# A change to a kernel

A Trainium2 kernel in raw Bass. Each change is traced through the code before it is run; then its result is given, and at the end why.

## The inputs

From the reference program:

~~~python
kernel_name = 'mk_conv_attn_hybrid_d2_conv_nchw256_r4_57004c'
~~~

The reference program's inputs, by name, type and shape:

~~~text
x: float32 [8, 64, 56, 56]
L0_conv_weight: float32 [64, 576]
L1_attn_Wq: float32 [64, 64]
L1_attn_bq: float32 [64]
L1_attn_Wk: float32 [64, 64]
L1_attn_bk: float32 [64]
L1_attn_Wv: float32 [64, 64]
L1_attn_bv: float32 [64]
L1_ffn_gate_w: float32 [64, 16]
L1_ffn_gate_b: float32 [16]
L1_ffn_w1: float32 [16, 64, 128]
L1_ffn_w2: float32 [16, 64, 128]
L1_ffn_w3: float32 [16, 128, 64]
~~~

## The kernel

This version passes the check below. Parts that the changes do not touch are left out, as marked.

~~~python
import concourse.bass as bass
from concourse import mybir
from contextlib import ExitStack
f32 = mybir.dt.float32
f32r = mybir.dt.float32r
i32 = mybir.dt.int32
u32 = mybir.dt.uint32
ALU = mybir.AluOpType
ACT = mybir.ActivationFunctionType
AX = mybir.AxisListType
BATCHES, CHANNELS, SIDE = 8, 64, 56
TOKENS = SIDE * SIDE
ROWS = 8
CHUNK = ROWS * SIDE
CHUNKS = TOKENS // CHUNK
ALL = BATCHES * CHUNKS
TILE = 112
PER = CHUNK // TILE
TILES = TOKENS // TILE
PAD = SIDE + 2
TAPS = 9
EXPERTS, HIDDEN, TOP = 16, 128, 2
SLOTS = 128
SORTED_MOST = TOP * TOKENS // SLOTS + EXPERTS - 1
# ... lines 25 to 45 stand in the diff
class Link:
    def __init__(self, engine, sem, start):
        self.engine, self.sem, self.start, self.count = engine, sem, start, 0
    def __call__(self, instruction, apart=False):
        instruction.then_inc(self.sem, 1)
        self.count += 1
        (wait_apart if apart else type(self.engine).wait_ge)(self.engine, self.sem, ONE + self.start + self.count)
class At:
    def __init__(self, u, c):
        self.u, self.c, self.static = u, c, isinstance(c, int)
        self.n = CHUNKS * u + c
        self.attends = 0 <= u < BATCHES
        self.ahead = self.attends and not (u == BATCHES - 1 and self.static and c == CHUNKS - 1)
        self.next_u = u + 1 if self.static and c == CHUNKS - 1 else u
        self.next_c = 0 if self.static and c == CHUNKS - 1 else c + 1
    def index(self, stage):
        first = CHUNKS * self.u - LAG[stage] + (self.c if self.static else 1)
        last = first if self.static else first + CHUNKS - 3
        if last < 0:
            return 0
        if first >= ALL:
            return ALL
        return CHUNKS * self.u - LAG[stage] + self.c
    def active(self, stage):
        if stage == "held":
            return self.attends
        if stage == "stats":
            return 0 <= self.u + 2 < BATCHES
        first = CHUNKS * self.u - LAG[stage] + (self.c if self.static else 1)
        return 0 <= first < ALL
    def batch(self, stage):
        return (CHUNKS * self.u - LAG[stage] + (self.c if self.static else 1)) // CHUNKS
    def chunk(self, stage):
        return self.index(stage) - CHUNKS * self.batch(stage)
# ... lines 80 to 88 left out
def build(nc, x, conv_w, wq, bq, wk, bk, wv, bv, gate_w, gate_b, w1, w2, w3, out):
    def scratch(name, shape):
        return nc.dram_tensor(name, shape, f32, kind="Internal").ap()
    sorted_x = [scratch(f"sorted_x{p}", (SORTED_TILES * SLOTS, CHANNELS)) for p in range(2)]
# ... lines 93 to 97 left out
    with ctx:
        def sb(name, shape, dt=f32):
            return ctx.enter_context(nc.sbuf_tensor(name, shape, dt))
        def pb(name, shape, dt=f32):
            return ctx.enter_context(nc.psum_tensor(name, shape, dt))
        ident = sb("ident", [128, 128])
        pair_mean = sb("pair_mean", [128, 128])
        before = sb("before", [TILE, TILE])
        ones = sb("ones", [TILE, TILE])
        minus_half = sb("minus_half", [128, PER])
# ... lines 108 to 130 left out
        xg_lo = sb("xg_lo", [128, ROWS + 2, PAD], f32r)
        x_conv = sb("x_conv", [CHANNELS, CHUNK])
# ... lines 133 to 139 stand in the diff
        xn_lo = sb("xn_lo", [128, CHUNK], f32r)
        qk_f = sb("qk_f", [128, 2, CHUNK])
# ... lines 142 to 154 left out
        t_now = sb("t_now", [TILE, PER, CHANNELS])
        xn2 = sb("xn2", [TILE, TILES, CHANNELS])
# ... lines 157 to 164 left out
        gates = sb("gates", [TILE, 4, 2, TILES])
# ... lines 166 to 181 left out
        fx = sb("fx", [SLOTS, SLICE, 2, CHANNELS])
# ... lines 183 to 186 left out
        hid = sb("hid", [SLOTS, 2, HIDDEN])
        hidT = sb("hidT", [HIDDEN, 2 * SLOTS])
# ... lines 189 to 195 left out
        ps_m = [pb(f"ps_m{i}", [128, 512]) for i in range(2)]
        ps_o = pb("ps_o", [128, 512])
        ps_x = pb("ps_x", [128, 512])
        ps_y = pb("ps_y", [128, 512])
        ps_z = pb("ps_z", [128, 512])
        started = ctx.enter_context(nc.semaphore("started"))
        names = """weights_in w12_in w_twice wt_done wt_ready w_link bq_ready consts pool_chain
            w12_link w12_ready x_st_in stats_done gn_link gn_mean_ready gn_mean_done gn_dev_ready gn_var_done
            gn_var_ready gn_rstd_ready gn_scale_ready xh_in xg_ready xg_hi_ready xg_lo_ready border_ready
            conv_done xconv_ready tt_done tok_ready ln_link ln_var ln_rstd xn_ready xt_done v_ready xn_hi_ready
# ... lines 206 to 214 stand in the diff
        block = ctx.enter_context(nc.Block())
        def cols(c):
            return bass.ds(c * CHUNK, CHUNK)
        def tiles(c):
            return bass.ds(c * PER, PER)
# ... lines 220 to 226 left out
        def _(sp):
            sp.wait_ge(started, 1)
            for half in range(2):
                rows = slice(64 * half, 64 * half + 64)
                sp.dma_start(raw_w[rows, 0:TAPS * CHANNELS], conv_w).then_inc(s["weights_in"], 16)
                for m, w in enumerate((wq, wk, wv)):
                    to = (TAPS + m) * CHANNELS
                    sp.dma_start(raw_w[rows, to:to + CHANNELS], w).then_inc(s["weights_in"], 16)
                sp.dma_start(bq_raw[rows, :], bq.rearrange("(c a) -> c a", a=1)).then_inc(s["weights_in"], 16)
                sp.dma_start(bk_s[rows, :], bk.rearrange("(c a) -> c a", a=1)).then_inc(s["weights_in"], 16)
            sp.dma_start(w_out[CHANNELS:VCOLS, 0:CHANNELS], bv.rearrange("(a c) -> a c", a=1)).then_inc(s["weights_in"], 16)
            sp.dma_start(gate_bb[:], gate_b.rearrange("(a c) -> a c", a=1).partition_broadcast(TILE)
                         .rearrange("p a c -> p (a c)")).then_inc(s["weights_in"], 16)
            sp.dma_start(gate_s[:], gate_w).then_inc(s["weights_in"], 16)
            sp.dma_start(w3s[:], w3.rearrange("e h c -> h e c")).then_inc(s["weights_in"], 16)
            def load_halo(b, c, first, rows, count):
                wait_apart(sp, s["xconv_ready"], ONE + count)
                for half in range(2):
# ... lines 245 to 250 stand in the diff
                    wait_apart(sp, s["stats_done"], ONE + n)
                    for half in range(2):
                        sp.dma_start(x_st[64 * half:64 * half + 64, :], x_v[at.u + 2, :, cols(at.c)])\
                            .then_inc(s["x_st_in"], 16)
                if at.active("combine"):
                    k = at.index("combine")
                    wait_apart(sp, s["c_ready"], ONE + k)
                    sp.dma_start(tc[:].rearrange("p a c -> p (a c)"),
                                 kept[bass.ds(k, 1)].rearrange("a p c -> (a p) c")).then_inc(s["tc_in"], 16)
                if at.u == -2 and at.static and at.c == CHUNKS - 1:
                    load_halo(0, 0, 0, slice(1, ROWS + 2), 0)
                if at.u == -1:
                    for pair in [at.c, at.c + 1] if at.static and at.c == CHUNKS - 1 else [at.c]:
                        wait_apart(sp, s["w12_ready"], ONE + pair)
                        for half in range(2):
                            for m, w in enumerate((w1, w2)):
                                sp.dma_start((th, up)[m][64 * half:64 * half + 64],
                                             w[bass.ds(pair * 2, 2)].rearrange("e c h -> c e h")).then_inc(s["w12_in"], 16)
                if at.active("post"):
                    r = at.index("post")
                    wait_apart(sp, s["o_used"], ONE + r + 1)
                    sp.dma_start(kept[bass.ds(r, 1)].rearrange("a p c -> (a p) c"),
                                 t_now[:].rearrange("p a c -> p (a c)")).then_inc(s["t_out_dma"], 16)
                if at.active("pre") and following is not None:
                    b, c, rows = following
                    load_halo(b, c, c * ROWS - 1 if rows.start == 0 else 0, rows, at.index("pre") + 1)
                if at.active("combine"):
# ... lines 278 to 283 stand in the diff
                    if at.batch("experts") >= 2:
# ... lines 285 to 300 stand in the diff
                    body(At(u, 0))
                    break
                body(At(u, 0), (u + 1, 1, everything))
                with sp.Fori(1, CHUNKS - 2) as c:
# ... lines 305 to 308 left out
            sp.wait_ge(s["stored"], ONE + 16 * ALL)
        @block.gpsimd
        def _(pool):
# ... lines 312 to 345 left out
            for p in range(2):
                for c in range(CHUNKS):
                    g.dma_start(sorted_x[p][c * SLICE * SLOTS:(c + 1) * SLICE * SLOTS]
                                .rearrange("(t p) c -> p t c", p=SLOTS), fy[:]).then_inc((s["scattered"], s["gathered"])[p], 16)
            pool.wait_ge(s["scattered"], ZEROS + 0)
            pool.wait_ge(s["gathered"], ZEROS + 0)
            def scatter(at):
                m, b = at.index("scatter"), at.batch("scatter")
# ... lines 354 to 360 stand in the diff
                for j in range(PER):
                    for k in range(TOP):
                        g.indirect_dma_start(
                            out=sorted_x[b % 2], out_offset=bass.IndirectOffsetOnAxis(ap=slot_to[:, k, j:j + 1], axis=0),
                            in_=row_now[:, j, :], in_offset=None).then_inc(s["scattered"], 16)
            def gather(at):
# ... lines 367 to 369 left out
                g.tensor_copy(slot_of[:], slot[:, b % 4, :, tiles(at.chunk("combine"))]).then_inc(s["slot_of_ready"], 1)
                wait_apart(pool, s["slot_of_ready"], ONE + k + 1)
                for j in range(PER):
                    for m, got in enumerate((got1, got2)):
                        g.indirect_dma_start(
                            out=got[:, j, :], out_offset=None, in_=sorted_y[b % 2],
                            in_offset=bass.IndirectOffsetOnAxis(ap=slot_of[:, m, j:j + 1], axis=0)).then_inc(s["gathered"], 16)
            def norm1(at):
                wait_apart(pool, s["ln_var"], ONE + at.index("pre") + 1)
# ... lines 379 to 390 stand in the diff
            iterations(pool, body)
        @block.scalar
        def _(act):
# ... lines 394 to 398 left out
            def normed(at):
                n, rows = at.index("pre"), halo(at)
                act.wait_ge(s["gn_scale_ready"], ONE + at.batch("pre") + 1)
# ... lines 402 to 405 left out
            def hold(at):
                wait_apart(act, s["o_used"], ONE + at.n)
                a.activation(tok_held[:], tok[:, tiles(at.c), :], ACT.Copy).then_inc(s["held"], 1)
            def tokens(at):
                n = at.index("pre")
                if at.attends:
                    act.wait_ge(s["held"], ONE + at.n + 1)
# ... lines 413 to 416 left out
            def turned(at):
# ... lines 418 to 420 left out
                a.activation(xn_hi[:], ps_y[:, 0:CHUNK], ACT.Copy).then_inc(s["xn_hi_ready"], 1)
                a.activation(v_s[at.batch("pre") % 2][:, tiles(at.c), 0:CHANNELS], xn[:, :, 0, :], ACT.Copy)\
                    .then_inc(s["v_ready"], 1)
            def query(at):
# ... lines 425 to 429 left out
            def key(at):
# ... lines 431 to 435 left out
            def turned2(at):
                r = at.index("post")
# ... lines 438 to 449 stand in the diff
                a.activation(out_s[:], ps_y[0:CHANNELS, 0:CHUNK], ACT.Copy).then_inc(s["out_ready"], 1)
            def expert(at, name, pair):
                f = at.index("experts") * PAIRS + pair
                if name == "fx":
                    act.wait_ge(s["fx_t_done"], ONE + f + 1)
                    act.wait_ge(s["h_done"], ONE + f)
                    a.activation(fx_hi[:], ps_z[:, 0:2 * SLOTS], ACT.Copy).then_inc(s["fx_hi_ready"], 1)
                elif name == "hidden":
                    act.wait_ge(s["h_done"], ONE + f + 1)
                    act.wait_ge(s["hid_ready"], ONE + f)
                    a.activation(th[:], ps_x[:].rearrange("p (t m h) -> p t m h", t=2, m=2)[:, :, 0, :],
                                 ACT.Tanh, scale=0.5).then_inc(s["th_ready"], 1)
# ... lines 462 to 477 stand in the diff
                a.activation(q_max[:], q_a[:, bass.ds(n % 2, 1), :].rearrange("p a c -> p (a c)").bitcast(f32), ACT.Copy)\
                    .then_inc(s["qmax_ready"], 1)
# ... lines 480 to 483 left out
            def body(at):
                if at.active("post"):
                    act.wait_ge(s["pv_done"], ONE + at.index("post") * TILES + TILES)
                    act.wait_ge(s["outp_done"], ONE + at.index("post"))
                    a.activation(z_s[:], ps_o[0:VCOLS, 0:CHUNK], ACT.Copy).then_inc(s["z_ready"], 1)
                for i in range(TILES):
                    if at.attends:
                        act.wait_ge(s["s_done"], ONE + at.n * TILES + (i + 1))
                        a.activation(prob[i % 4][:], ps_s[i % 2][0:TILE, 0:CHUNK], ACT.Exp).then_inc(s["p_ready"], 1)
# ... lines 493 to 499 stand in the diff
                        next_queries(at.n + 1)
                    if i == TILES - 1 and at.ahead:
                        next_shift(at.n + 1)
                if at.u == -1 and at.static and at.c == CHUNKS - 1:
# ... lines 504 to 507 left out
        def _(dve):
# ... lines 509 to 513 left out
            twice = xg_f[:].rearrange("p h w -> p (h w)")[:, 0:512]
            hi = k_a[0][:, 0:512]
            for g in range(3):
# ... lines 517 to 523 left out
                to = wT[:, 4 * g:4 * g + many, :].rearrange("p a b -> p (a b)")
                v.tensor_copy(to[0:64, :], ps_x[0:64, 0:128 * many])
                v.tensor_copy(hi[64:128, 0:128 * many], ps_x[64:128, 0:128 * many]).then_inc(s["w_link"], 1)
# ... lines 527 to 533 left out
            def expert_weights(pair, keys):
                dve.wait_ge(s["w12_in"], ONE + (pair + 1) * 4 * 16)
                dve.wait_ge(s["k_ready"], ONE + keys)
                for m, raw in enumerate((th, up)):
                    to = w12[:, bass.ds(pair * 2, 2), m * HIDDEN:(m + 1) * HIDDEN]
# ... lines 539 to 541 left out
                    dve.wait_ge(s["w12_link"], ONE + pair * 3 + 2 * m + 1)
                    last = v.tensor_tensor(to[64:128], raw[64:128], hi[64:128].bitcast(f32), ALU.subtract)
                    if m == 0:
                        last.then_inc(s["w12_link"], 1)
# ... lines 546 to 552 stand in the diff
                                     ALU.subtract))
                link(v.tensor_tensor(ln_q[:], ln_c[:], ln_c[:], ALU.mult))
# ... lines 555 to 561 stand in the diff
                v.bn_stats(gn_stats[:, bass.ds(at.c, 1), :].rearrange("p a b -> p (a b)"), x_st[:]).then_inc(s["stats_done"], 1)
                if not (at.static and at.c == CHUNKS - 1):
# ... lines 564 to 578 left out
            def normed(at):
                n, rows = at.index("pre"), halo(at)
# ... lines 581 to 583 left out
                v.tensor_copy(xg_hi[inner], xg_f[:, rows, :]).then_inc(s["xg_hi_ready"], 1)
# ... lines 585 to 592 left out
            def conv(at):
# ... lines 594 to 596 left out
                v.tensor_tensor(x_conv[:], ps_z[0:CHANNELS, 0:CHUNK],
                                xh[0:CHANNELS, 1:ROWS + 1, :].rearrange("p h w -> p (h w)"), ALU.add)\
                    .then_inc(s["xconv_ready"], 1)
# ... lines 600 to 606 stand in the diff
                                ln_s[:, 3, :].unsqueeze(2).unsqueeze(3).to_broadcast([TILE, PER, 2, CHANNELS]),
                                ALU.mult).then_inc(s["xn_ready"], 1)
            def turned(at):
                n = at.index("pre")
                dve.wait_ge(s["xn_hi_ready"], ONE + n + 1)
                v.tensor_tensor(xn_lo[:], ps_y[:, 0:CHUNK], xn_hi[:].bitcast(f32), ALU.subtract).then_inc(s["xn_lo_ready"], 1)
            def query(at):
                n, to = at.index("pre"), q_hl
# ... lines 615 to 620 left out
            def key(at):
# ... lines 622 to 630 left out
            def next_queries(n, c):
# ... lines 632 to 634 left out
                here = bass.ds(n % 2, 1)
# ... lines 636 to 638 left out
                v.tensor_copy(flat(q_a[64:128, here, :]), q_hl[0:64, cols(c)].bitcast(f32)).then_inc(s["qa_ready"], 1)
            def reduces(n, which):
                for m in which:
                    dve.wait_ge(s["max_done"], ONE + n * TILES + (m + 1))
                    v.tensor_reduce(max_part[:, m // CHUNKS, m % CHUNKS:m % CHUNKS + 1],
                                    ps_m[m % 2][0:TILE, 0:CHUNK], AX.X, ALU.max).then_inc(s["max_red"], 1)
            def max_total(n):
                dve.wait_ge(s["max_red"], ONE + (n + 1) * TILES)
                dve.wait_ge(s["shiftT_done"], ONE + n)
                v.tensor_reduce(max_neg[:], max_part[:], AX.X, ALU.max, negate=True).then_inc(s["maxneg_ready"], 1)
            def attended(at):
# ... lines 650 to 652 left out
                dve.wait_ge(s["held"], ONE + r + 1)
# ... lines 654 to 662 left out
            def rows(at):
                m = at.index("scatter")
                dve.wait_ge(s["scattered"], ZEROS + m * (16 * TOP * PER))
                v.tensor_copy(row_now[:], xn2[:, tiles(at.chunk("scatter")), :]).then_inc(s["row_ready"], 1)
# ... lines 667 to 681 stand in the diff
                wait_apart(dve, s["logit_used"], ONE + r + 1)
                for j in range(PER):
                    last = v.max(top8[:, j, :], logit[:, j, :])
                link(last, True)
                for j in range(PER):
                    last = v.max_index(top8_i[:, j, :], top8[:, j, :], logit[:, j, :])
                v.tensor_tensor(gate_d[:], top8[:, :, 1], top8[:, :, 0], ALU.subtract).then_inc(s["gate_d_ready"], 1)
                link(last)
                link(v.tensor_copy(top_f[:], top8_i[:, :, 0:TOP]))
                for m, pick in enumerate((pick1, pick2)):
                    last = v.tensor_tensor(pick[:, :, here].rearrange("p e t -> p t e"),
# ... lines 693 to 698 stand in the diff
                v.tensor_tensor(gates[:, b % 4, 1, here], gate_e[:], gates[:, b % 4, 0, here], ALU.mult)\
                    .then_inc(s["gate_ready"], 1)
            flat3 = lambda t: t[:].rearrange("p e t -> p (e t)")
# ... lines 702 to 707 stand in the diff
            def route_rank(b, link):
                link(v.tensor_tensor_scan(flat3(upto), not_first[:], flat3(in_tile), 0.0, ALU.mult, ALU.add))
                link(v.tensor_scalar(total_i[:], upto[:, :, TILES - 1], float(SLOTS - 1), None, ALU.add))
# ... lines 711 to 714 left out
            def route_runs(b, link):
# ... lines 716 to 720 left out
            def route_start(b, link):
                link(v.tensor_tensor(upto[:], upto[:], run_start[:].unsqueeze(2).to_broadcast([TILE, EXPERTS, TILES]), ALU.add))
            def route_slot(b, link, m):
                link(v.tensor_tensor(picks[:], (pick1, pick2)[m][:], upto[:], ALU.mult))
                link(v.tensor_reduce(slot_f[:, m, :], picks[:].rearrange("p e t -> p t e"), AX.X, ALU.add))
            def route_slots(b, link):
                v.tensor_copy(slot[:, b % 4, :, :], slot_f[:]).then_inc(s["slots_ready"], 1)
                dve.wait_ge(s["slots_ready"], ONE + b + 1)
            def route_experts(b, link, part):
                share = SORTED_TILES // 5
                these = slice(part * share, (part + 1) * share)
                ended = flat3(picks)[:, 0:share * EXPERTS].rearrange("p (j e) -> p j e", e=EXPERTS)
                link(v.tensor_tensor(ended, run_end[:].unsqueeze(1).to_broadcast([TILE, share, EXPERTS]),
                                     tile_f[:, these].unsqueeze(2).to_broadcast([TILE, share, EXPERTS]), ALU.is_le))
                link(v.tensor_reduce(tile_expert_f[:, these], ended, AX.X, ALU.add))
# ... lines 736 to 744 stand in the diff
                if name == "fx":
                    dve.wait_ge(s["fx_hi_ready"], ONE + f + 1)
                    v.tensor_tensor(fx_lo[:], ps_z[:, 0:2 * SLOTS], fx_hi[:].bitcast(f32), ALU.subtract)\
                        .then_inc(s["fx_lo_ready"], 1)
                elif name == "hidden":
                    dve.wait_ge(s["th_ready"], ONE + f + 1)
                    both = ps_x[:].rearrange("p (t m h) -> p t m h", t=2, m=2)
                    v.scalar_tensor_tensor(out=up[:], in0=th[:], scalar=1.0, in1=both[:, :, 0, :],
                                           op0=ALU.add, op1=ALU.mult).then_inc(s["f_link"], 1)
                    dve.wait_ge(s["f_link"], ONE + f + 1)
                    dve.wait_ge(s["ht_done"], ONE + f)
                    v.tensor_tensor(hid[:], up[:], both[:, :, 1, :], ALU.mult).then_inc(s["hid_ready"], 1)
            def combine(at):
                k, b = at.index("combine"), at.batch("combine")
                dve.wait_ge(s["gathered"], ZEROS + (k + 1) * (16 * TOP * PER))
                dve.wait_ge(s["tc_in"], ONE + (k + 1) * 16)
                link = Link(dve, s["c_link"], k * 2)
                for m, got in enumerate((got1, got2)):
                    last = v.tensor_tensor(got[:], got[:], gates[:, b % 4, m, tiles(at.chunk("combine"))].unsqueeze(2)
                                           .to_broadcast([TILE, PER, CHANNELS]), ALU.mult)
                link(last)
                link(v.tensor_tensor(got1[:], got1[:], got2[:], ALU.add))
# ... lines 767 to 773 stand in the diff
                b = at.batch("post")
                done = 0
                link = Link(dve, s["rt_link"], b * 22)
                for i in range(TILES):
                    if at.ahead:
                        reach = max_reach(i)
                        reduces(at.n + 1, range(done, reach))
                        done = reach
# ... lines 782 to 791 stand in the diff
                    if i == NEXT_QUERIES and at.ahead:
                        next_queries(at.n + 1, at.next_c)
# ... lines 794 to 805 left out
        def _(pe):
# ... lines 807 to 809 left out
            twice = xg_f[:].rearrange("p h w -> p (h w)")
# ... lines 811 to 818 left out
            def maxima(n, u, which):
                for m in which:
                    if m == 0:
                        pe.wait_ge(s["qmax_ready"], ONE + n + 1)
                    if m >= 2:
                        pe.wait_ge(s["max_red"], ONE + n * TILES + (m - 1))
# ... lines 825 to 853 left out
            class Bank:
                def __init__(self):
                    self.readers = []
                def take(self, *readers):
# ... lines 858 to 864 stand in the diff
                pe.wait_ge(s["xg_lo_ready"], ONE + n + 1)
                for k in range(TAPS):
                    for part in (xg_hi, xg_lo):
# ... lines 868 to 870 left out
            def tokens(at):
# ... lines 872 to 878 left out
            def turned(at):
# ... lines 880 to 890 left out
            def attended(at):
# ... lines 892 to 898 left out
            def turned2(at):
                r = at.index("post")
                bank_y.take(("r_t_ready", r + 1))
                wait_apart(pe, s["r_xn_ready"], ONE + r + 1)
                for j in range(PER):
                    last = t.transpose(ps_y[0:CHANNELS, j * TILE:(j + 1) * TILE], xn2_now[:, j, :], ident[0:TILE, 0:TILE])
                last.then_inc(s["r_t_done"], 1)
            def gate(at):
                r = at.index("post")
                bank_y.take(("logit_used", r + 1))
                for j in range(PER):
# ... lines 910 to 916 stand in the diff
                for j in range(PER):
                    last = t.transpose(ps_y[0:CHANNELS, j * TILE:(j + 1) * TILE], t_out[:, j, :], ident[0:TILE, 0:TILE])
                last.then_inc(s["c_t_done"], 1)
            def stats(at):
# ... lines 921 to 929 left out
            def route_total(b):
                bank_y.take(("total_ready", b + 1))
                pe.wait_ge(s["picks_ready"], ONE + b + 1)
                t.matmul(ps_y[0:TILE, 0:EXPERTS * TILES], ones[:], flat_picks, start=True, stop=True).then_inc(s["total_done"], 1)
            def route_rank(b):
                bank_y.take(("rank_ready", b + 1))
                t.matmul(ps_y[0:TILE, 0:EXPERTS * TILES], before[:], flat_picks, start=True, stop=True).then_inc(s["rank_done"], 1)
            picked = {}
# ... lines 938 to 945 stand in the diff
                        last = t.transpose(ps_z[:, j * SLOTS:(j + 1) * SLOTS],
                                           fx[:, 2 * pair + j, :, :].rearrange("p a b -> p (a b)"), ident[:])
                    last.then_inc(s["fx_t_done"], 1)
                    picked[pair] = [pe.value_load(
                        tile_expert[0:1, at.batch("experts") % 4,
                                    bass.ds(at.chunk("experts") * SLICE + 2 * pair + j, 1)],
                        min_val=0, max_val=EXPERTS - 1) for j in range(2)]
                elif name == "hidden":
                    bank_x.take(("hid_ready", f + 1))
                    pe.wait_ge(s["fx_lo_ready"], ONE + f + 1)
                    for j in range(2):
                        for part in (fx_hi, fx_lo):
                            last = t.matmul(ps_x[:, j * 2 * HIDDEN:(j + 1) * 2 * HIDDEN], part[:, j * SLOTS:(j + 1) * SLOTS],
                                            w12[:, bass.ds(picked[pair][j], 1), :].rearrange("p a b -> p (a b)"),
# ... lines 960 to 986 stand in the diff
                     ("gn_var_ready", min(max(at.u + 2, 0), BATCHES))]
                routes = at.static and at.c == 0 and at.active("post")
                done = 0
                for i in range(TILES):
# ... lines 991 to 994 left out
                    if at.ahead:
                        reach = max_reach(i)
                        maxima(at.n + 1, at.next_u, range(done, reach))
                        done = reach
# ... lines 999 to 1010 stand in the diff
                    shift(at.n + 1)
                if at.attends:
                    weigh(at, TILES - 1)
                if at.u == -1 and at.static and at.c == CHUNKS - 1:
                    maxima(0, 0, range(TILES))
                    bank_y.take()
                    shift(0)
# ... lines 1018 to 1024 stand in the diff
    import numpy as np
# ... lines 1026 to 1036 left out
~~~

## The check

Each version is built for the chip and then run in the instruction-level simulator with its race detector on. The run must end, and the outputs must be finite and agree with the reference within bounds. A version can fail by a data race, a semaphore race, a deadlock, NaN or inf, wrong values, a read of memory that it has not written, or a refusal by the build. The simulator fills memory that was never written with NaN and refuses most reads of bytes that still belong to an earlier tile.

## Change 1, to the kernel above

~~~diff
--- before.py
+++ after.py
@@ -25,21 +25,22 @@
 SLICE = -(-SORTED_MOST // CHUNKS)
 PAIRS = SLICE // 2
 SORTED_TILES = SLICE * CHUNKS
+FX_PARTS = ((0, 3), (3, PAIRS))
 VCOLS = CHANNELS + 1
 GN_EPS, LN_EPS = 1e-5, 1e-5
 ONE = 1
 ZEROS = 16 * CHUNKS
 assert SLICE % 2 == 0 and TOKENS % CHUNK == 0
 LAG = {"pre": -CHUNKS, "post": 1, "scatter": 1 + CHUNKS, "experts": 1 + 2 * CHUNKS, "combine": 1 + 3 * CHUNKS}
-STEPS = [(0, "scatter", "scatter"), (0, "pre", "normed"), (1, "post", "attended"), (2, "pre", "conv"),
-         (2, "held", "hold"), (3, "pre", "tokens"), (4, "pre", "norm1"), (5, "pre", "turned"), (6, "pre", "query"), (7, "pre", "key"),
-         (7, "combine", "gather"), (7, "scatter", "rows"), (8, "post", "norm2"), (9, "post", "turned2"), (10, "post", "gate"),
-         (15, "combine", "combine"), (18, "stats", "stats")]
-EXPERT_STEPS = [(1 + 5 * g, "fx", g) for g in range(PAIRS)] + [(2 + 5 * g, "hidden", g) for g in range(PAIRS)] + \
-               [(4 + 5 * g, "turn", g) for g in range(PAIRS)] + [(6 + 5 * g, "down", g) for g in range(PAIRS)]
-EXPERT_STEPS.sort(key=lambda x: (x[0], {"down": 0, "fx": 1, "hidden": 2, "turn": 3}[x[1]]))
-NEXT_QUERIES = 9
-MAX_FROM, MAX_TO = 11, 26
+STEPS = [(0, "pre", "normed"), (1, "post", "attended"), (2, "post", "norm2"), (2, "held", "hold"),
+         (3, "scatter", "rows"), (3, "pre", "conv"), (4, "post", "apply2"), (5, "pre", "tokens"),
+         (6, "post", "turned2"), (7, "pre", "norm1"), (8, "post", "gate"), (9, "post", "gate_exp"),
+         (9, "pre", "apply1"), (10, "post", "gates"), (10, "pre", "turned"), (12, "pre", "query"), (13, "pre", "key"),
+         (18, "combine", "combine"), (19, "combine", "combined"), (21, "stats", "stats")]
+EXPERT_STEPS = sorted((at + 5 * g, order, name, g) for g in range(PAIRS)
+                      for at, order, name in ((0, 1, "fx"), (2, 3, "hidden"), (5, 0, "turn"), (7, 2, "down")))
+NEXT_QUERIES = 11
+MAX_FROM, MAX_TO = 13, 27
 def wait_apart(engine, sem, value):
     engine.wait_ge(sem, value)
     engine.nop(nofuse=True)
@@ -133,7 +134,9 @@
         tok = sb("tok", [TILE, TILES, CHANNELS])
         tok_held = sb("tok_held", [TILE, PER, CHANNELS])
         ln_s = sb("ln_s", [TILE, 4, PER])
+        ln2_s = sb("ln2_s", [TILE, 4, PER])
         ln_c = sb("ln_c", [TILE, PER, CHANNELS])
+        ln2_c = sb("ln2_c", [TILE, PER, CHANNELS])
         ln_q = sb("ln_q", [TILE, PER, CHANNELS])
         xn = sb("xn", [TILE, PER, 2, CHANNELS])
         xn_hi = sb("xn_hi", [128, CHUNK], f32r)
@@ -206,9 +209,9 @@
             xn_lo_ready q_done k_done q_f_ready k_f_ready qk_link q_ready k_ready
             qa_ready qmax_ready max_done max_red maxneg_ready shiftT_done shift_ready s_done p_ready pv_done
             z_ready outp_done o_link o_used t_out_dma
-            ln2_link r_var r_rstd r_xn_ready r_t_done r_t_ready logit_done r_link logit_used gate_d_ready gate_e_ready
+            ln2_link r_var r_rstd r_xn_ready r_t_done r_t_ready logit_done r_link gates_link logit_used gate_d_ready gate_e_ready
             gate_ready picks_ready total_done total_ready rank_done rank_ready rt_link slots_ready experts_ready
-            slot_to_ready row_ready held scattered fx_in fx_t_done fx_hi_ready fx_lo_ready h_done th_ready f_link hid_ready ht_done
+            slot_to_ready row_ready held scattered fx_a_in fx_b_in fx_t_done fx_hi_ready fx_lo_ready h_done th_ready f_link hid_ready ht_done
             ht_ready y_done fy_ready fy_out slot_of_ready gathered tc_in c_link c_ready c_t_done out_ready
             stored""".split()
         s = {n: ctx.enter_context(nc.semaphore(n)) for n in names}
@@ -245,6 +248,21 @@
                     sp.dma_start(xh[64 * half:64 * half + 64, rows, :].rearrange("p h w -> p (h w)"),
                                  x_v[b, :, bass.ds(first * SIDE, (rows.stop - rows.start) * SIDE)])\
                         .then_inc(s["xh_in"], 16)
+            def load_slice(at, part):
+                nxt = At(at.next_u, at.next_c) if at.static else None
+                active, b, c, f = (at.active("experts"), at.batch("experts"), at.chunk("experts") + 1,
+                                   at.index("experts") + 1) if nxt is None else \
+                    (nxt.active("experts"), nxt.batch("experts"), nxt.chunk("experts"), nxt.index("experts"))
+                first, last = FX_PARTS[part]
+                if active:
+                    if part == 0:
+                        wait_apart(sp, s["scattered"], ZEROS + (b + 1) * (16 * TOP * TILES))
+                    if nxt is None or f > 0:
+                        wait_apart(sp, s["fx_t_done"], ONE + (f - 1) * PAIRS + last)
+                    for twice in range(2):
+                        sp.dma_start(fx[:, 2 * first:2 * last, twice, :],
+                                     sorted_x[b % 2][bass.ds((c * SLICE + 2 * first) * SLOTS, 2 * (last - first) * SLOTS)]
+                                     .rearrange("(t p) c -> p t c", p=SLOTS)).then_inc((s["fx_a_in"], s["fx_b_in"])[part], 16)
             def body(at, following=None):
                 if at.active("stats"):
                     n = at.n + 2 * CHUNKS
@@ -278,6 +296,7 @@
                     k = at.index("combine")
                     wait_apart(sp, s["out_ready"], ONE + k + 1)
                     sp.dma_start(out_v[at.batch("combine"), :, cols(at.chunk("combine"))], out_s[:]).then_inc(s["stored"], 16)
+                load_slice(at, 0)
                 if at.active("experts"):
                     f = at.index("experts")
                     wait_apart(sp, s["fy_ready"], ONE + (f + 1) * PAIRS)
@@ -285,16 +304,7 @@
                         wait_apart(sp, s["gathered"], ZEROS + (at.batch("experts") - 1) * (16 * TOP * TILES))
                     sp.dma_start(sorted_y[at.batch("experts") % 2][bass.ds(at.chunk("experts") * (SLICE * SLOTS), SLICE * SLOTS)]
                                  .rearrange("(t p) c -> p t c", p=SLOTS), fy[:]).then_inc(s["fy_out"], 16)
-                nxt = At(at.next_u, at.next_c) if at.static else None
-                active, b, c, f = (at.active("experts"), at.batch("experts"), at.chunk("experts") + 1,
-                                   at.index("experts") + 1) if nxt is None else \
-                    (nxt.active("experts"), nxt.batch("experts"), nxt.chunk("experts"), nxt.index("experts"))
-                if active:
-                    wait_apart(sp, s["scattered"], ZEROS + (b + 1) * (16 * TOP * TILES))
-                    wait_apart(sp, s["fx_t_done"], ONE + f * PAIRS)
-                    for twice in range(2):
-                        sp.dma_start(fx[:, :, twice, :], sorted_x[b % 2][bass.ds(c * (SLICE * SLOTS), SLICE * SLOTS)]
-                                     .rearrange("(t p) c -> p t c", p=SLOTS)).then_inc(s["fx_in"], 16)
+                load_slice(at, 1)
             everything = slice(0, ROWS + 2)
             for u in range(-2, BATCHES + 4):
                 if u == BATCHES + 3:
@@ -354,7 +364,8 @@
                 wait_apart(pool, s["slots_ready"], ONE + b + 1)
                 wait_apart(pool, s["scattered"], ZEROS + m * (16 * TOP * PER))
                 if b >= 2:
-                    wait_apart(pool, s["fx_in"], ONE + (b - 1) * CHUNKS * 32)
+                    wait_apart(pool, s["fx_a_in"], ONE + (b - 1) * CHUNKS * 32)
+                    wait_apart(pool, s["fx_b_in"], ONE + (b - 1) * CHUNKS * 32)
                 g.tensor_copy(slot_to[:], slot[:, b % 4, :, tiles(at.chunk("scatter"))]).then_inc(s["slot_to_ready"], 1)
                 wait_apart(pool, s["slot_to_ready"], ONE + m + 1)
                 wait_apart(pool, s["row_ready"], ONE + m + 1)
@@ -379,12 +390,11 @@
                 g.tensor_tensor(ln_s[:, 3, :], ln_s[:, 2, :], minus_half[0:TILE, :], ALU.pow).then_inc(s["ln_rstd"], 1)
             def norm2(at):
                 wait_apart(pool, s["r_var"], ONE + at.index("post") + 1)
-                g.tensor_tensor(ln_s[:, 3, :], ln_s[:, 2, :], minus_half[0:TILE, :], ALU.pow).then_inc(s["r_rstd"], 1)
-            events = {"scatter": scatter, "gather": gather, "norm1": norm1, "norm2": norm2}
+                g.tensor_tensor(ln2_s[:, 3, :], ln2_s[:, 2, :], minus_half[0:TILE, :], ALU.pow).then_inc(s["r_rstd"], 1)
             def body(at):
-                for _, stage, name in STEPS_POOL:
-                    if name in events and at.active(stage):
-                        events[name](at)
+                for stage, name in (("post", norm2), ("pre", norm1), ("combine", gather), ("scatter", scatter)):
+                    if at.active(stage):
+                        name(at)
                 if at.active("stats") and at.static and at.c == CHUNKS - 1:
                     wait_apart(pool, s["gn_var_ready"], ONE + at.u + 3)
                     g.tensor_tensor(gn_rstd[:], gn_var[:], minus_half[:, 0:1], ALU.pow).then_inc(s["gn_rstd_ready"], 1)
@@ -438,12 +448,12 @@
                 act.wait_ge(s["r_t_done"], ONE + r + 1)
                 act.wait_ge(s["logit_done"], ONE + r)
                 a.activation(xn2T[:], ps_y[0:CHANNELS, 0:CHUNK], ACT.Copy).then_inc(s["r_t_ready"], 1)
-            def gate(at):
+            def gate_exp(at):
                 r = at.index("post")
                 act.wait_ge(s["gate_d_ready"], ONE + r + 1)
                 act.wait_ge(s["gate_ready"], ONE + r)
                 a.activation(gate_e[:], gate_d[:], ACT.Exp).then_inc(s["gate_e_ready"], 1)
-            def combine(at):
+            def combined(at):
                 k = at.index("combine")
                 act.wait_ge(s["c_t_done"], ONE + k + 1)
                 act.wait_ge(s["stored"], ONE + k * 16)
@@ -462,16 +472,16 @@
                 elif name == "turn":
                     act.wait_ge(s["ht_done"], ONE + f + 1)
                     act.wait_ge(s["y_done"], ONE + f)
-                    a.activation(hidT[:], ps_z[:, 0:2 * SLOTS], ACT.Copy).then_inc(s["ht_ready"], 1)
+                    a.activation(hidT[:], (ps_z if at.attends else ps_m[0])[:, 0:2 * SLOTS], ACT.Copy).then_inc(s["ht_ready"], 1)
                 else:
                     act.wait_ge(s["y_done"], ONE + f + 1)
                     if pair == 0:
                         act.wait_ge(s["fy_out"], ONE + at.index("experts") * 16)
                     a.activation(fy[:, 2 * pair:2 * pair + 2, :],
-                                 ps_x[:, 0:2 * CHANNELS].rearrange("p (t c) -> p t c", c=CHANNELS),
+                                 (ps_x if at.attends else ps_m[1])[:, 0:2 * CHANNELS].rearrange("p (t c) -> p t c", c=CHANNELS),
                                  ACT.Copy, scale=0.5).then_inc(s["fy_ready"], 1)
             events = {"normed": normed, "hold": hold, "tokens": tokens, "turned": turned, "query": query, "key": key,
-                      "turned2": turned2, "gate": gate, "combine": combine}
+                      "turned2": turned2, "gate_exp": gate_exp, "combined": combined}
             def next_queries(n):
                 act.wait_ge(s["qa_ready"], ONE + n + 1)
                 wait_apart(act, s["max_done"], ONE + n * TILES)
@@ -493,7 +503,7 @@
                     for step, stage, name in STEPS:
                         if step == i and name in events and at.active(stage):
                             events[name](at)
-                    for step, name, pair in EXPERT_STEPS:
+                    for step, _, name, pair in EXPERT_STEPS:
                         if step == i and at.active("experts"):
                             expert(at, name, pair)
                     if i == NEXT_QUERIES and at.ahead:
@@ -546,7 +556,7 @@
                         dve.wait_ge(s["w12_link"], ONE + pair * 3 + 2)
                 last.then_inc(s["w12_ready"], 1)
                 dve.wait_ge(s["w12_ready"], ONE + pair + 1)
-            def layer_norm(link, source, var_sem, rstd_sem, n):
+            def layer_norm(link, source, var_sem, ln_c, ln_s):
                 link(v.tensor_reduce(ln_s[:, 0, :], source, AX.X, ALU.add))
                 link(v.tensor_scalar(ln_s[:, 1, :], ln_s[:, 0, :], 1.0 / CHANNELS, None, ALU.mult))
                 link(v.tensor_tensor(ln_c[:], source, ln_s[:, 1, :].unsqueeze(2).to_broadcast([TILE, PER, CHANNELS]),
@@ -555,7 +565,6 @@
                 link(v.tensor_reduce(ln_s[:, 1, :], ln_q[:], AX.X, ALU.add))
                 v.tensor_scalar(ln_s[:, 2, :], ln_s[:, 1, :], 1.0 / CHANNELS, LN_EPS, ALU.mult, ALU.add)\
                     .then_inc(s[var_sem], 1)
-                dve.wait_ge(s[rstd_sem], ONE + n + 1)
             def stats(at):
                 n = at.n + 2 * CHUNKS
                 dve.wait_ge(s["x_st_in"], ONE + (n + 1) * 32)
@@ -600,7 +609,10 @@
             def norm1(at):
                 n = at.index("pre")
                 dve.wait_ge(s["tok_ready"], ONE + n + 1)
-                layer_norm(Link(dve, s["ln_link"], n * 5), tok[:, tiles(at.c), :], "ln_var", "ln_rstd", n)
+                layer_norm(Link(dve, s["ln_link"], n * 5), tok[:, tiles(at.c), :], "ln_var", ln_c, ln_s)
+            def apply1(at):
+                n = at.index("pre")
+                dve.wait_ge(s["ln_rstd"], ONE + n + 1)
                 dve.wait_ge(s["xt_done"], ONE + n)
                 dve.wait_ge(s["v_ready"], ONE + n)
                 v.tensor_tensor(xn[:], ln_c[:].unsqueeze(2).to_broadcast([TILE, PER, 2, CHANNELS]),
@@ -667,15 +679,18 @@
             def norm2(at):
                 r = at.index("post")
                 dve.wait_ge(s["o_used"], ONE + r + 1)
-                layer_norm(Link(dve, s["ln2_link"], r * 5), t_now[:], "r_var", "r_rstd", r)
+                layer_norm(Link(dve, s["ln2_link"], r * 5), t_now[:], "r_var", ln2_c, ln2_s)
+            def apply2(at):
+                r = at.index("post")
+                dve.wait_ge(s["r_rstd"], ONE + r + 1)
                 for to in (xn2[:, tiles(at.chunk("post")), :], xn2_now[:]):
-                    last = v.tensor_tensor(to, ln_c[:], ln_s[:, 3, :].unsqueeze(2).to_broadcast([TILE, PER, CHANNELS]),
+                    last = v.tensor_tensor(to, ln2_c[:], ln2_s[:, 3, :].unsqueeze(2).to_broadcast([TILE, PER, CHANNELS]),
                                            ALU.mult)
                 last.then_inc(s["r_xn_ready"], 1)
             def gate(at):
                 r, b, here = at.index("post"), at.batch("post"), tiles(at.chunk("post"))
                 dve.wait_ge(s["logit_done"], ONE + r + 1)
-                link = Link(dve, s["r_link"], r * 6)
+                link = Link(dve, s["r_link"], r * 4)
                 v.tensor_tensor(logit[:], ps_y[0:TILE, 0:PER * EXPERTS].rearrange("p (t e) -> p t e", e=EXPERTS),
                                 gate_bb[:].unsqueeze(1).to_broadcast([TILE, PER, EXPERTS]), ALU.add)\
                     .then_inc(s["logit_used"], 1)
@@ -693,6 +708,9 @@
                                            expert_f[:].unsqueeze(1).to_broadcast([TILE, PER, EXPERTS]),
                                            top_f[:, :, m:m + 1].to_broadcast([TILE, PER, EXPERTS]), ALU.is_equal)
                 link(last)
+            def gates_of(at):
+                r, b, here = at.index("post"), at.batch("post"), tiles(at.chunk("post"))
+                link = Link(dve, s["gates_link"], r * 2)
                 dve.wait_ge(s["gate_e_ready"], ONE + r + 1)
                 link(v.tensor_scalar(gate_d[:], gate_e[:], 1.0, None, ALU.add))
                 link(v.reciprocal(gates[:, b % 4, 0, here], gate_d[:]))
@@ -702,6 +720,7 @@
             def route_pick(b):
                 dve.wait_ge(s["gate_ready"], ONE + (b + 1) * CHUNKS)
                 v.tensor_tensor(picks[:], pick1[:], pick2[:], ALU.add).then_inc(s["picks_ready"], 1)
+            def route_total(b, link):
                 dve.wait_ge(s["total_done"], ONE + b + 1)
                 v.tensor_copy(flat3(in_tile), ps_y[0:TILE, 0:EXPERTS * TILES]).then_inc(s["total_ready"], 1)
                 dve.wait_ge(s["total_ready"], ONE + b + 1)
@@ -736,9 +755,9 @@
                 if part == 4:
                     v.tensor_scalar(tile_expert[:, b % 4, :], tile_expert_f[:], float(EXPERTS - 1), None, ALU.min)\
                         .then_inc(s["experts_ready"], 1)
-            ROUTE = {12: route_rank, 13: route_runs, 14: route_start, 16: lambda b, l: route_slot(b, l, 0),
-                     17: lambda b, l: route_slot(b, l, 1), 18: route_slots,
-                     **{19 + k: (lambda b, l, k=k: route_experts(b, l, k)) for k in range(5)}}
+            ROUTE = {13: route_total, 14: route_rank, 15: route_runs, 16: route_start, 17: lambda b, l: route_slot(b, l, 0),
+                     18: lambda b, l: route_slot(b, l, 1), 19: route_slots,
+                     **{20 + k: (lambda b, l, k=k: route_experts(b, l, k)) for k in range(5)}}
             route_links = {}
             def expert(at, name, pair):
                 f = at.index("experts") * PAIRS + pair
@@ -767,7 +786,8 @@
                 dve.wait_ge(s["c_t_done"], ONE + k)
                 v.tensor_tensor(t_out[:], tc[:], got1[:], ALU.add).then_inc(s["c_ready"], 1)
             events = {"normed": normed, "conv": conv, "norm1": norm1, "turned": turned, "query": query, "key": key,
-                      "attended": attended, "rows": rows, "norm2": norm2, "gate": gate, "combine": combine,
+                      "apply1": apply1, "attended": attended, "rows": rows, "norm2": norm2, "apply2": apply2, "gate": gate,
+                      "gates": gates_of, "combine": combine,
                       "stats": stats}
             def body(at):
                 routes = at.static and at.c == 0 and at.active("post")
@@ -782,10 +802,10 @@
                     for step, stage, name in STEPS:
                         if step == i and name in events and at.active(stage):
                             events[name](at)
-                    for step, name, pair in EXPERT_STEPS:
+                    for step, _, name, pair in EXPERT_STEPS:
                         if step == i and at.active("experts"):
                             expert(at, name, pair)
-                    if routes and i == 11:
+                    if routes and i == 12:
                         route_pick(b)
                     if routes and i in ROUTE:
                         ROUTE[i](b, link)
@@ -858,7 +878,7 @@
                     for name, count in self.readers:
                         wait_apart(pe, s[name], ONE + count)
                     self.readers = list(readers)
-            bank_x, bank_y, bank_z = Bank(), Bank(), Bank()
+            bank_x, bank_y, bank_z, bank_turn, bank_down = Bank(), Bank(), Bank(), Bank(), Bank()
             def conv(at):
                 n = at.index("pre")
                 bank_z.take(("xconv_ready", n + 1))
@@ -910,7 +930,7 @@
                     last = t.matmul(ps_y[0:TILE, j * EXPERTS:(j + 1) * EXPERTS], xn2T[:, j * TILE:(j + 1) * TILE],
                                     gate_s[:], start=True, stop=True)
                 last.then_inc(s["logit_done"], 1)
-            def combine(at):
+            def combined(at):
                 k = at.index("combine")
                 bank_y.take(("out_ready", k + 1))
                 wait_apart(pe, s["c_ready"], ONE + k + 1)
@@ -938,8 +958,10 @@
             def expert(at, name, pair):
                 f = at.index("experts") * PAIRS + pair
                 if name == "fx":
+                    for (first, _), part in zip(FX_PARTS, ("fx_a_in", "fx_b_in")):
+                        if pair == first:
+                            pe.wait_ge(s[part], ONE + (at.index("experts") + 1) * 32)
                     if pair == 0:
-                        pe.wait_ge(s["fx_in"], ONE + (at.index("experts") + 1) * 32)
                         pe.wait_ge(s["experts_ready"], ONE + at.batch("experts") + 1)
                     bank_z.take(("fx_lo_ready", f + 1))
                     for j in range(2):
@@ -960,27 +982,30 @@
                                             start=(part is fx_hi), stop=(part is fx_lo))
                     last.then_inc(s["h_done"], 1)
                 elif name == "turn":
-                    bank_z.take(("ht_ready", f + 1))
+                    (bank_z if at.attends else bank_turn).take(("ht_ready", f + 1))
                     pe.wait_ge(s["hid_ready"], ONE + f + 1)
                     for j in range(2):
-                        last = t.transpose(ps_z[:, j * SLOTS:(j + 1) * SLOTS], hid[:, j, :], ident[:])
+                        last = t.transpose((ps_z if at.attends else ps_m[0])[:, j * SLOTS:(j + 1) * SLOTS], hid[:, j, :],
+                                           ident[:])
                     last.then_inc(s["ht_done"], 1)
                 else:
-                    bank_x.take(("fy_ready", f + 1))
+                    (bank_x if at.attends else bank_down).take(("fy_ready", f + 1))
                     pe.wait_ge(s["ht_ready"], ONE + f + 1)
                     for j in range(2):
-                        last = t.matmul(ps_x[:, j * CHANNELS:(j + 1) * CHANNELS], hidT[:, j * SLOTS:(j + 1) * SLOTS],
+                        last = t.matmul((ps_x if at.attends else ps_m[1])[:, j * CHANNELS:(j + 1) * CHANNELS], hidT[:, j * SLOTS:(j + 1) * SLOTS],
                                         w3s[:, bass.ds(picked[pair][j], 1), :].rearrange("p a b -> p (a b)"),
                                         start=True, stop=True)
                     last.then_inc(s["y_done"], 1)
             events = {"conv": conv, "tokens": tokens, "turned": turned,
                       "query": lambda at: project(at, 0, "q_f_ready", "q_done"),
                       "key": lambda at: project(at, 1, "k_f_ready", "k_done"),
-                      "attended": attended, "turned2": turned2, "gate": gate, "combine": combine, "stats": stats}
+                      "attended": attended, "turned2": turned2, "gate": gate, "combined": combined, "stats": stats}
             def body(at):
                 pre, post, f, k = (at.index(n) for n in ("pre", "post", "experts", "combine"))
                 bank_x.readers = [("fy_ready", f * PAIRS)]
                 bank_z.readers = [("ht_ready", f * PAIRS), ("xconv_ready", pre)]
+                bank_turn.readers = [("ht_ready", f * PAIRS), ("max_red", ALL * TILES)]
+                bank_down.readers = [("fy_ready", f * PAIRS), ("max_red", ALL * TILES)]
                 bank_y.readers = [] if at.attends and not (at.static and at.c == 0) else \
                     [("k_f_ready", pre), ("logit_used", post), ("out_ready", k),
                      ("rank_ready", min(max(at.u - (at.static and at.c == 0), 0), BATCHES)),
@@ -999,12 +1024,12 @@
                     for step, stage, name in STEPS:
                         if step == i and name in events and at.active(stage):
                             events[name](at)
-                    for step, name, pair in EXPERT_STEPS:
+                    for step, _, name, pair in EXPERT_STEPS:
                         if step == i and at.active("experts"):
                             expert(at, name, pair)
-                    if routes and i == 11:
+                    if routes and i == 13:
                         route_total(at.batch("post"))
-                    if routes and i == 12:
+                    if routes and i == 14:
                         route_rank(at.batch("post"))
                 if at.ahead:
                     bank_y.take()
@@ -1018,7 +1043,6 @@
             iterations(pe, body)
 def max_reach(i):
     return min(TILES, max(0, -(-(i - MAX_FROM + 1) * TILES // (MAX_TO - MAX_FROM))))
-STEPS_POOL = sorted(STEPS, key=lambda step: {"norm1": 0, "gather": 1, "norm2": 2, "scatter": 3}.get(step[2], 4))
 INPUTS = ["x", "L0_conv_weight", "L1_attn_Wq", "L1_attn_bq", "L1_attn_Wk", "L1_attn_bk", "L1_attn_Wv", "L1_attn_bv",
           "L1_ffn_gate_w", "L1_ffn_gate_b", "L1_ffn_w1", "L1_ffn_w2", "L1_ffn_w3"]
 def kernel(**inputs):
~~~

### Trace

1. Hunks in order.
 - Constants: FX_PARTS added, STEPS and EXPERT_STEPS rescheduled, NEXT_QUERIES 9→11, maxima window 11..26→13..27.
 - Buffers ln2_s and ln2_c; semaphores gates_link, and fx_a_in/fx_b_in in place of fx_in.
 - SP: `load_slice` in two parts, part 0 ahead of the fy store.
 - Pool: scatter waits on both fx semaphores; norm2 uses ln2_s; fixed event order norm2, norm1, gather, scatter.
 - ScalarE: gate→gate_exp, combine→combined; turn and down read ps_m when not attending.
 - VectorE: layer_norm split from apply1/apply2, gate split from gates_of, route_total split from route_pick, ROUTE shifted by one or two.
 - PE: two new Bank objects, split fx waits, turn/down targets, route at 13/14. STEPS_POOL removed.

2. Constants: SORTED_MOST = 49+15 = 64, SLICE = 10, PAIRS = 5, TILES = 28, ALL = 56. Expert steps for pair g are fx 5g, hidden 2+5g, turn 5+5g, down 7+5g. The last down lands at 27, the last trip of `range(TILES)`, so none is lost. `max_reach(13)` = 2, `max_reach(16)` = 8, `max_reach(26)` = 28: all maxima are issued.

3. Can part 0 overwrite fx still being read? It writes tiles 0..5 and waits fx_t_done ≥ ONE+(f-1)*5+3, which is pairs 0..2 of the current slice. Part 1 writes tiles 6..9 and waits (f-1)*5+5. For f=0 there is no earlier reader. In the dynamic loop f is index+1 ≥ 1. Source rows (c*10+2*first)*128 run for 768 and 512 rows, matching `fx[:, 0:6]` and `fx[:, 6:10]`. PE waits fx_a_in at pair 0 and fx_b_in at pair 3, each ONE+(slice+1)*32, two DMAs of 16.

4. Can increments of two slices mix on one of those semaphores? The Trainium skill's DMA page warns that two DMAs in flight on one semaphore make intermediate values meaningless. Part 0 of slice f+1 is issued only after fx_t_done for slice f pair 2, which PE reaches after its own fx_a_in wait for slice f. Part 1 likewise. Both DMAs inside a slice are awaited together at the full 32.

5. sorted_x reuse: scatter of batch b≥2 overwrites parity b%2 after both fx semaphores reach (b-1)*7*32, covering every load of batch b-2. Reads wait in part 0 for all scatters of the batch; part 1 follows on the same SP queue after that wait.

6. SP cycle? Part 0 in iteration t waits for scatter t and fx pair 2 of t. Scatter t waits row_ready from VectorE step 3 and slots_ready from the previous iteration at latest. The fy store then waits fy_ready. The printed waits reach back to iteration t or earlier, never t+1.

7. Pool order: norm2 waits r_var (VectorE step 2), norm1 waits ln_var (step 7), gather feeds combine at 18, scatter needs row_ready (step 3). VectorE needs r_rstd at 4 and ln_rstd at 9, before anything late in Pool's list. Two lines of gather's waits are left out.

8. Layer norm buffers. norm2 writes ln2_c and ln2_s; Pool reads and writes ln2_s; apply2 waits r_rstd. norm1 keeps ln_c and ln_s. The shared ln_q is written, linked, reduced and linked in each call before the other begins, apart from the final reduce, whose link is also waited. Next overwrites follow apply on the same queue. The skill describes VectorE as strict FIFO.

9. xn2: rows at step 3 reads chunk(scatter); apply2 at step 4 writes chunk(post), which is the same chunk since the lags differ by 7. The read is issued first on the same FIFO engine, and row_now takes the copy before the overwrite.

10. Gate counts: the Link in gate is called four times (max, max_index, top_f, pick), matching r*4. gates_of calls it twice, matching r*2. gate_d is rewritten only after gate_e_ready, so ScalarE's read is over. route_pick at 12 follows gates at 10.

11. Route: PE total 13, VectorE total 13, PE rank 14, VectorE rank 14. At 13 PE runs key first and bank_y.take waits k_f_ready; the scalar and vector key steps precede the route there. Rank waits total_ready; combined at 19 then waits rank_ready through the Bank. slots_ready comes at 19 of c=0, and that batch's scatter starts at c=1.

12. Key order: next_queries (11) now precedes key (13), so qmax_ready no longer implies the new keys. At c=6 the maxima for the next batch start at PE step 13, ahead of that step's key projection. Is key chunk 6 read too early, or does PE block itself? `max_part[:, m // CHUNKS, m % CHUNKS...]` makes chunk 6 first needed at m=6. At step 13 only m=0,1 run. PE reaches m=6 at step 16 and waits max_red for m=4, which VectorE reduces at step 15, behind key at 13 in its queue. So even without another wait the printed max_red chain orders VectorE's key writes first. Any direct key wait in maxima is in left-out lines; the printed m==0 block holds only qmax_ready.

13. q_hl: next_queries reads columns next_c while query writes columns c of the following batch. These differ, and at c=6 column 0 was written six iterations earlier.

14. Bank z: fx0 (0), conv (3), turn0 (5), fx1 (5). Turn sorts before fx on all three engines, so conv's and turn's readers are met in order. Bank x at 7: down0 then hidden1, ScalarE in the same order. hidden1's hid write waits ht_done of turn0 at 5; turn1 at 10 waits y_done of down0 at 7. No circle appears.

15. Drain phase, u≥8: turn uses ps_m[0], down ps_m[1], 256 and 128 fp32 columns, inside one bank. Initial readers include max_red ≥ ONE+56*28, the exact number of reduces made, so it is reachable. Resetting bank_z to ht_ready and bank_x to fy_ready remains sound, because ht_ready implies fx_lo_ready and fy_ready implies hid_ready through the expert chain. ScalarE and PE choose by the same `at.attends`.

16. Registers: picked[pair] for two pairs is now live at once, kept under separate keys; fx of pair g+1 does not replace pair g's. Growth in SBUF is 1088 bytes per partition.

17. Weighing: the riskiest new access is the chunk-6 key read by maxima after key moved behind next_queries; step 12's max_red wait closes it. The bank resets close by step 15. Left-out key and gather waits leave some doubt. The forecast is a pass.

Verdict before the run: it passes the check (chance of passing: 80 in 100).

### Result

The version failed with a data race.

~~~text
RaceCondition: Single-core race (core 0)
WRITE(xn2) without proper synchronization with prior op READ(xn2) which is DVE instruction #929, but this WRITE is only synchronized with DVE instructions through #928.
Prior Instruction I-10382 : DVE TensorCopy out=[dt.float32@row_now_set:[[256, 112], [1, 256]]] in=[dt.float32@xn2_set:R[DVE_tmp_10389][[1792, 112], [1, 256]]]  update:S[row_ready]++1
Current Instruction I-10395 : DVE TensorTensor wait:S[r_rstd]>=R[DVE_tmp_10334] out=[dt.float32@xn2_set:R[DVE_tmp_10389][[1792, 112], [1, 256]]] in=[dt.float32@ln2_c_set:[[256, 112], [1, 256]], dt.float32@ln2_s_set+12:[[16, 112], [1, 4], [0, 64]]] op=AluOpType.mult 
~~~

## Trying a fix

The message names VectorE's own `row_now` copy, #929, reading `xn2`, and the multiply in `apply2` that overwrites the same slice while ordered only through #928. `rows` and `post` address the same chunk because their lags differ by 7. Step 9 trusted issue order, which is not completion. Formerly `rows` ran at step 7 and the whole norm at step 8, so the links in `layer_norm` waited on instructions behind the copy. The new `STEPS` puts `norm2` at 2, `rows` at 3 and `apply2` at 4; the links now precede the copy, and the `r_rstd` wait covers only that earlier work. The repair has to supply a wait on the copy's completion. `row_ready` counts it, reaching ONE + scatter index + 1. Waiting in `apply2` keeps the new schedule.

~~~diff
--- before.py
+++ after.py
@@ -684,4 +684,6 @@
                 r = at.index("post")
                 dve.wait_ge(s["r_rstd"], ONE + r + 1)
+                if at.active("scatter"):
+                    dve.wait_ge(s["row_ready"], ONE + at.index("scatter") + 1)
                 for to in (xn2[:, tiles(at.chunk("post")), :], xn2_now[:]):
                     last = v.tensor_tensor(to, ln2_c[:], ln2_s[:, 3, :].unsqueeze(2).to_broadcast([TILE, PER, CHANNELS]),
~~~

The wait orders both `apply2` writes after the copy. It counts only the copy issued one step earlier on the same queue, so it cannot deadlock, and the next `row_ready` increment comes after it. The guard leaves out iterations in which `rows` does not run. No space or semaphore is added. Later phases, above all the split `fx` loads and the drain through `ps_m`, had not been reached and could hide a second fault, but their printed counts agree. Chance of passing: 82 in 100.

The patched version passed the check.

The pass confirms that the missing `row_ready` wait was the fault and that the split `fx` loads and the `ps_m` drain hid no second one under this check; the patched version was not run on a chip. The patch cures the fault. It gives up only `apply2` starting before the copy completes and keeps the new schedule. The other hunks passed together; none was tested alone.

## Why change 1 failed

The rule is the message's: program order on VectorE does not order a read before a later write of the same bytes. Some wait or an explicit drain ahead of the write has to cover the read's completion. In the kernel before the change, waits inside `layer_norm`, on links raised by instructions issued after the copy, stood between the copy and the write.

Whether the race would do harm on a chip is not shown here; neither version was run on one.

The trace in hindsight. Step 9 went wrong. It found the right pair and the equal chunk, then closed with "The read is issued first on the same FIFO engine, and row_now takes the copy before the overwrite." Issue order was taken for completion order. The Trainium skill's VectorE page says that its DRAIN is not a data-visibility fence, and the kernel itself puts link waits between VectorE instructions.

Listing the VectorE waits between the copy and the write would have pointed to it: `apply2` had only its `r_rstd` wait. `conv` also runs between the two at step 3; its waits are in left-out lines, but the message shows that they do not cover the copy. Step 17 then named the chunk-6 key read as the riskiest access and did not weigh the `xn2` pair.

Step 8 uses the same weak ground in "Next overwrites follow apply on the same queue". No race was reported there, and the patched version passes with those lines unchanged. What orders them is the links: those of `gate`, for example, come between `apply2` and the next `norm2`. The recounted figures, 1088 bytes, 768 and 512 rows and maxima reaches 2, 8 and 28, hold.

To carry over. When an engine's block is split or rescheduled, find for each overwrite a wait or an explicit drain that covers the completion of the earlier read of the same bytes, even on the same engine. Check whether semaphore waits that used to fall between the two now come before both.
